# A change to a kernel

A Trainium2 kernel in raw Bass. Each change is traced through the code before it is run; then its result is given, and at the end why.

## The inputs

The reference program's inputs, by name, type and shape:

~~~text
L0_attn_x: float32 [8, 512, 128]
L0_attn_ln_w: float32 [128]
L0_attn_ln_b: float32 [128]
L0_attn_in_proj_w: float32 [128, 512]
L0_attn_conv_w: float32 [256, 4]
L0_attn_conv_b: float32 [256]
L0_attn_x_proj_w: float32 [256, 40]
L0_attn_dt_proj_w: float32 [8, 256]
L0_attn_dt_proj_b: float32 [256]
L0_attn_A_log: float32 [256, 16]
L0_attn_D_param: float32 [256]
L0_attn_out_proj_w: float32 [256, 128]
L0_attn_res_scale: float32 [1]
L0_ffn_router_w: float32 [128, 14]
L0_ffn_rms_w: float32 [14, 128]
L0_ffn_w1: float32 [14, 128, 256]
L0_ffn_w2: float32 [14, 256, 128]
L0_ffn_rms_w_s: float32 [2, 128]
L0_ffn_w1_s: float32 [2, 128, 256]
L0_ffn_w2_s: float32 [2, 256, 128]
L1_attn_w_q: float32 [128, 64]
L1_attn_w_k: float32 [128, 64]
L1_attn_w_v1: float32 [128, 64]
L1_attn_w_v2: float32 [64, 128]
L1_ffn_ln_scale: float32 [128]
L1_ffn_ln_bias: float32 [128]
L1_ffn_gate_w: float32 [8, 128]
L1_ffn_Wg: float32 [8, 128, 256]
L1_ffn_Wu: float32 [8, 128, 256]
L1_ffn_Wd: float32 [8, 256, 128]
L1_ffn_sWg: float32 [128, 256]
L1_ffn_sWu: float32 [128, 256]
L1_ffn_sWd: float32 [256, 128]
~~~

## The kernel

This version passes the check below. Parts that the changes do not touch are left out, as marked.

~~~python
import concourse.bass as bass
from concourse import mybir
from contextlib import ExitStack
def mamba_moe_attention_moe_kernel(nc: bass.Bass, A: dict, out: bass.AP):
    f32 = mybir.dt.float32
    bf16 = mybir.dt.bfloat16
    f32r = mybir.dt.float32r
    i32 = mybir.dt.int32
    ALU = mybir.AluOpType
    ACT = mybir.ActivationFunctionType
    AX = mybir.AxisListType
    P = 128
    NB, L, D = A["L0_attn_x"].shape
    TPB = L // P
    NT = NB * TPB
    NTOK = NB * L
    DI = A["L0_attn_D_param"].shape[0]
    NG = DI // P
    TAPS = A["L0_attn_conv_w"].shape[1]
    PAD = TAPS - 1
    NS = A["L0_attn_A_log"].shape[1]
# ... lines 22 to 26 left out
    HID = A["L0_ffn_w1"].shape[2]
    NH = HID // P
    KD = A["L1_attn_w_q"].shape[1]
    GW = 16
# ... lines 31 to 34 left out
    NEG = -1e30
    R = 512
    CAP = NTOK
# ... lines 38 to 43 stand in the diff
            return ctx.enter_context(nc.sbuf_tensor(name, shape, dt))
        def sem(name):
# ... lines 46 to 51 stand in the diff
        cmask = sb("cmask", [P, P], bf16)
        identb = sb("identb", [P, P], bf16)
        eps = sb("eps", [P, 1])
# ... lines 55 to 65 left out
        sm = sb("sm", [P, 20, NT])
        iot = sb("iot", [P, NT, GW])
        tri = sb("tri", [P, P], bf16)
        ones = sb("ones", [P, P], bf16)
        onehot = sb("onehot", [P, E0 * NT], bf16)
        cum = sb("cum", [P, E0], bf16)
# ... lines 72 to 81 stand in the diff
        vrows = sb("vrows", [10, P])
        rs_sb = sb("rs_sb", [P, 1])
        lnbr = sb("lnbr", [P, P])
# ... lines 85 to 87 left out
        with ExitStack() as early:
            dt = early.enter_context(nc.sbuf_tensor("softplus_dt", [P, NG, NTOK], f32))
            arena = early.enter_context(nc.sbuf_tensor("arena", [P, 40, L], f32))
            sel = early.enter_context(nc.sbuf_tensor("sel", [NS, NS, P], f32))
        ring = arena[:, 16:36, :]
        XW = NB * (PAD + L)
# ... lines 94 to 108 stand in the diff
        x_hi = sb("x_hi", [P, 2, L], f32r)
        x_lo = sb("x_lo", [P, 2, L], f32r)
        h_hi = sb("h_hi", [P, 4, L], f32r)
        h_lo = sb("h_lo", [P, 4, L], f32r)
        hs = sb("hs", [P, 4, L])
# ... lines 114 to 121 stand in the diff
        xnt = ring[:, 14:16, :].rearrange("p j (q d) -> p j q d", d=D)
        gl0 = tail[:, :].rearrange("p (q t e) -> p q t e", t=NT, e=GW)
        SPAN = (2, 1)
        GTS = [n * TPB for n in SPAN]
        NGRS = [NB // n for n in SPAN]
        SCRATCH, FIELD2, FIELD3, MASKS, BELOW = slice(0, 2), 2, 3, slice(4, 6), 6
        ps = [ctx.enter_context(nc.psum_tensor(f"ps{i}", [P, 2, L], f32)) for i in range(4)]
# ... lines 129 to 137 left out
        av, lt, dtr, bc_out = ring[:, 0:4, :], ring[:, 4:8, :], ring[:, 8:8 + NB, :], ring[:, 16:18, :]
# ... lines 139 to 147 left out
        TRN = [ps[2][:, 1, :], ps[3][:, 0, :]]
        RKS = [ps[3][:, 1, :], ps[1][:, 1, :]]
        SCORES = [ps[0][:, 0, :], ps[0][:, 1, :], ps[1][:, 0, :]]
        PT, QV = ps[2][:, 0, :], ps[3][:, 0, :]
# ... lines 152 to 158 stand in the diff
        carried = sem("carried")
        made_pe, made_act = sem("made_pe"), sem("made_act")
        VECS, GATES, CONST, SCALES, SIDES, PRODUCTS = range(1, 7)
        x_in = [sem(f"x_in{k}") for k in range(2)]
        taps_in = sem("taps_in")
        shared_in = sem("shared_in")
        shared_split = sem("shared_split")
        rms_ready = sem("rms_ready")
        zeroed = sem("zeroed")
        stored = sem("stored")
        step = sem("step")
        step_act = sem("step_act")
        step_pool = sem("step_pool")
        phase_done = sem("phase_done")
        def sems(prefix, names):
            return {n: sem(f"{prefix}_{n}") for n in names.split()}
        ln = [sems(f"ln{k}", "mom root " * (k > 1) + "num " * (k > 0) + "norm tr xT") for k in range(4)]
        pre = sems("pre", "wk wk_hi wk_lo x_lo conv xm xp dtr split dtp absd soft dsum dt")
        bc_sent = [sem(f"bc_sent{k}") for k in range(2)]
        bc_got = [sem(f"bc_got{k}") for k in range(2)]
# ... lines 179 to 197 stand in the diff
        def by_halves(t):
            return t.rearrange("p (b d) -> p b d", d=D)
        bc_d = nc.dram_tensor("bc_rows", (BC, NTOK), f32).ap()
# ... lines 201 to 251 left out
        def thrice_unrolled(first, second, third):
            for b in range(NB + 2):
                if b < NB:
                    first(b, b % 2)
                if 1 <= b <= NB:
                    second(b - 1, (b - 1) % 2)
                if b >= 2:
                    third(b - 2, b % 2)
# ... lines 260 to 266 stand in the diff
        def block_of(k, j):
            i = j - SHARED_FIRST[k]
            return i if 0 <= i < NBLK[k] else None
        def batch_at(k, j):
            return j if j < SHARED_FIRST[k] else j - NBLK[k]
        def job_of(k, i):
            return SHARED_FIRST[k] + i
        def start_of(k, j):
            blocks = min(max(j - SHARED_FIRST[k], 0), NBLK[k])
            return (j - blocks) * UNITS[k] + blocks * NH
# ... lines 277 to 281 left out
        def job_from(k, U):
            if not 0 <= U < units(k):
                return None
            j, q = unit(k, U)
            return None if q else j
# ... lines 287 to 291 left out
        def at_least(eng, s, n):
            if n > 0:
                eng.wait_ge(s, n)
        def turn(k, slots, i):
            before = 0 if k == 0 else (NBLK[0] + slots - 1 - i % slots) // slots
            return before + i // slots
# ... lines 298 to 316 left out
        def _(sp):
# ... lines 318 to 321 left out
            for h_ in range(2):
                w = slice(h_ * NT // 2, (h_ + 1) * NT // 2)
                sp.dma_start(x[:, w, :], x_d[:, w, :]).then_inc(x_in[h_], 16)
            for dst, src in smalls[1::2]:
                sp.dma_start(dst, src).then_inc(loaded, 16)
            for b in range(NB):
                sp.wait_ge(pre["split"], b + 1)
                sp.dma_start(bc_d[:, b * L:(b + 1) * L], bc_out[0:BC, b % 2, :]).then_inc(bc_sent[b % 2], 16)
            def bc_rows(b):
                at_least(sp, sc["bb"], dve_terms(NS * (b - 1)))
                at_least(sp, sc["bt"], b - 1)
                sp.dma_start(bc_in[0:NS, b % 2, :], bc_d[0:NS, b * L:(b + 1) * L]).then_inc(bc_got[b % 2], 16)
# ... lines 334 to 340 stand in the diff
            sp.wait_ge(phase_done, ended(3))
            bc_rows(0)
            for G in range(NM // 2):
                b, n_ = 2 * G // NS, 2 * G % NS
                at_least(sp, sc["hc"], item(2 * G - 7))
                src = bc_d[NS + n_:NS + n_ + 2, b * L:(b + 1) * L]
                sp.dma_start(cs[G % 4], src.unsqueeze(0).to_broadcast([P, 2, L])).then_inc(cs_in[G % 4], 16)
# ... lines 348 to 351 left out
            sp.wait_ge(phase_done, ended(4))
            for e in range(E0S):
                sp.dma_start(ws_raw[:, e * HID:(e + 1) * HID], A["L0_ffn_w1_s"][e]).then_inc(shared_in, 16)
                sp.dma_start(by_halves(ws_raw[:, (E0S + e) * HID:(E0S + e + 1) * HID]),
                             A["L0_ffn_w2_s"][e].rearrange("(b p) d -> p b d", p=P)).then_inc(shared_in, 16)
            def experts(k):
                s = mo[k]
# ... lines 359 to 399 stand in the diff
                sp.dma_start(ws_raw[:, c * HID:(c + 1) * HID], A[name]).then_inc(shared_in, 16)
            sp.dma_start(by_halves(ws_raw[:, DOWN]), A["L1_ffn_sWd"].rearrange("(b p) d -> p b d", p=P))\
                .then_inc(shared_in, 16)
            experts(1)
            for c in range(NB):
                sp.wait_ge(combined, NB + c + 1)
                w = slice(c * TPB, (c + 1) * TPB)
                sp.dma_start(out_d[:, w, :], x[:, w, :]).then_inc(stored, 16)
            sp.wait_ge(stored, 16 * NB)
        SHARED_IN = (16 * 2 * E0S, 16 * 2 * E0S + 16 * 3)
        W_IN = (16 * 3, 16 * 3)
        N_SMALL = 16 * len(smalls)
        @block.gpsimd
        def _(pool):
            n = [0]
            def link(ins):
                n[0] += 1
# ... lines 417 to 422 stand in the diff
                                         base=0, pattern=[[-1, P]], channel_multiplier=1))
            link(nc.gpsimd.memset(xT[:, :, 0:PAD], 0.0))
            link(nc.gpsimd.tensor_copy(xT_hi[:, :, 0:PAD], xT[:, :, 0:PAD]))
            link(nc.gpsimd.tensor_copy(xT_lo[:, :, 0:PAD], xT[:, :, 0:PAD]))
            pool.sem_inc(consts, 1)
# ... lines 428 to 433 left out
            link(nc.gpsimd.affine_select(out=sel[:, :, :], in_=sel[:, :, :], compare_op=ALU.not_equal, fill=1.0,
                                         base=0, pattern=[[-1, NS], [0, P]], channel_multiplier=1))
            link(nc.gpsimd.memset(eps[:, :], LN_EPS))
            link(nc.gpsimd.memset(identb[:, :], 0.0))
            link(nc.gpsimd.affine_select(out=identb[:, :], in_=identb[:, :], compare_op=ALU.not_equal, fill=1.0,
                                         base=0, pattern=[[-1, P]], channel_multiplier=1))
            link(nc.gpsimd.memset(cmask[:, :], 0.0))
            link(nc.gpsimd.affine_select(out=cmask[:, :], in_=cmask[:, :], compare_op=ALU.is_ge, fill=NEG,
                                         base=0, pattern=[[-1, P]], channel_multiplier=1))
            link(nc.gpsimd.iota(iot[:, :, :], pattern=[[0, NT], [-1, GW]], base=GW, channel_multiplier=0,
                                allow_small_or_imprecise_dtypes=True))
            link(nc.gpsimd.memset(tri[:, :], 1.0))
            link(nc.gpsimd.affine_select(out=tri[:, :], in_=tri[:, :], compare_op=ALU.is_gt, fill=0.0,
                                         base=0, pattern=[[1, P]], channel_multiplier=-1))
# ... lines 448 to 461 left out
            def output_term(N):
# ... lines 463 to 466 left out
                row = cs[N // 2 % 4][:, N % 2, :]
# ... lines 468 to 479 left out
            def split_weights(src, hi, lo, done):
                link(nc.gpsimd.tensor_copy(hi, src))
                nc.gpsimd.tensor_tensor(lo, src, hi, ALU.subtract).then_inc(done, 1)
            def send(k):
                GT = GTS[k]
                for G in range(NGRS[k]):
                    pool.wait_ge(ln[1 + 2 * k]["norm"], SPAN[k] * (G + 1))
                    pool.wait_ge(gt[k]["slot"], G + 1)
                    for t in range(G * GT, (G + 1) * GT):
                        for q in range(2):
# ... lines 490 to 514 stand in the diff
            link(nc.gpsimd.iota(order[:, :], pattern=[[1, 32]], base=0, channel_multiplier=0,
                                allow_small_or_imprecise_dtypes=True))
            link(nc.gpsimd.tensor_scalar(region[:, :], order[:, 0:E0], float(CAP // P), None, ALU.mult))
            pool.sem_inc(consts, 1)
            pool.wait_ge(shared_in, SHARED_IN[0])
            pool.wait_ge(rms_ready, 1)
            up = ws_raw[:, 0:E0S * HID].rearrange("p (e h) -> p e h", h=HID)
# ... lines 522 to 536 stand in the diff
            def link(ins):
                n[0] += 1
                ins.then_inc(step_act, 1)
                act.wait_ge(step_act, n[0])
            def evacuate(k, banks, scale=None, bias=None):
                s = ln[k]
                act.sem_inc(s["xT"], 2)
                def one(b, j):
                    act.wait_ge(s["tr"], b + 1 + 2)
                    carry(act)
                    dst = xT[:, bass.ds(b, 1), PAD:].rearrange("p o t -> p (o t)")
                    if scale is None:
                        nc.scalar.activation(dst, banks[j], ACT.Copy).then_inc(s["xT"], 1)
# ... lines 550 to 589 left out
            def softplus(b, j):
                act.wait_ge(pre["dtp"], b + 1)
                act.wait_ge(pre["dt"], b + 1 + 2)
                a, own = (t[:, 2 * (j % 2):2 * (j % 2) + 2, :] for t in (av, lt))
# ... lines 594 to 611 left out
            def decay(N):
                b, n_ = N // NS, N % NS
# ... lines 614 to 616 left out
                nc.scalar.activation(a[:, 1, 1:], dt[:, 1, b * L + 1:(b + 1) * L], ACT.Exp,
                                     scale=Aneg[:, 1, n_:n_ + 1]).then_inc(sc["da"], 1)
            def input_term(N):
                b, n_ = N // NS, N % NS
# ... lines 621 to 624 left out
                for q in range(TPB):
                    last = nc.scalar.activation(dbxT[k % 3][:, q, :], uT[b % 2][:, q, :], ACT.Copy,
                                                scale=bT[:, b % 2, q, n_:n_ + 1])
# ... lines 628 to 641 left out
            def copy_gated(b):
                act.wait_ge(po["tr"], b + 1)
                at_least(act, po["o"], b - 1)
                nc.scalar.activation(gy[b % 2], ps[1][:, :, :], ACT.Copy).then_inc(po["gc"], 1)
# ... lines 646 to 652 stand in the diff
                act.wait_ge(ln[1]["tr"], b + 1)
                nc.scalar.activation(xT[:, b, PAD:], TRN[b % 2], ACT.Copy).then_inc(ln[1]["xT"], 1)
# ... lines 655 to 668 left out
            def moe(k):
# ... lines 670 to 672 left out
                def high_x(j):
                    if j >= 2:
                        act.wait_ge(s["h"], start_of(k, j - 1))
                    dst = x_hi[:, j % 2, :]
                    i = block_of(k, j)
                    if i is None:
                        nc.scalar.activation(dst, xT[:, batch_at(k, j), PAD:], ACT.Copy).then_inc(s["xh"], 1)
# ... lines 680 to 690 stand in the diff
                    bank = ps[U % 4 // 2][:, U % 2, :]
                    nc.scalar.activation(hs[:, U % 4, :], bank, ACT.Silu)
                    at_least(act, s["mm2"], U - 3)
                    nc.scalar.activation(h_hi[:, U % 4, :], bank, ACT.Silu).then_inc(s["hi"], 1)
                def silu_gate(U):
                    act.wait_ge(s["g"], U + 1)
                    at_least(act, s["um"], U - 3)
                    nc.scalar.activation(hs[:, U % 4, :], ps[0][:, U % 2, :], ACT.Silu).then_inc(s["sil"], 1)
                def high_h(U):
                    act.wait_ge(s["um"], U + 1)
                    at_least(act, s["mm2"], U - 3)
                    nc.scalar.activation(h_hi[:, U % 4, :], hv[:, U % 2, :], ACT.Copy).then_inc(s["hi"], 1)
                def copy_y(j):
                    act.wait_ge(s["mm2"], start_of(k, j + 1))
                    at_least(act, s["tr"], j - 1)
                    nc.scalar.activation(ya[:, j % 2, :], ps[3][:, 0, :], ACT.Copy).then_inc(s["ye"], 1)
                high_x(0)
                for U in range(units(k) + 3):
                    if U < units(k):
                        (silu_gate if k else silu_twice)(U)
                    if k and 1 <= U <= units(k):
                        high_h(U - 1)
# ... lines 713 to 718 stand in the diff
            barrier(act, 7)
# ... lines 720 to 729 stand in the diff
            def root(k, b):
                act.wait_ge(ln[k]["mom"], b + 1)
                w = slice(b * TPB, (b + 1) * TPB)
                inverse_root(r1[:, w], var[:, w], 1.0 / D, ln[k]["root"])
            def router_root(G):
                act.wait_ge(gt[1]["rz"], G + 1)
                w = slice(G * GTS[1], (G + 1) * GTS[1])
                inverse_root(r2[:, w], t3[:, w], 1.0 / D, gt[1]["root"])
            def scaled_rows(k, b):
                act.wait_ge(ln[k]["num"], b + 1)
                if k == 2:
# ... lines 741 to 747 stand in the diff
                act.wait_ge(ln[k]["tr"], b + 1)
                nc.scalar.activation(xT[:, b, PAD:], RKS[1], ACT.Copy).then_inc(ln[k]["xT"], 1)
            def take_logits(b):
                act.wait_ge(gt[1]["lt"], b + 1)
                w = slice(b * TPB, (b + 1) * TPB)
                nc.scalar.activation(gl0[:, BELOW, w, 0:E1], RKS[1][:, 0:TPB * E1].rearrange("p (t e) -> p t e", e=E1),
                                     ACT.Copy).then_inc(gt[1]["tk"], 1)
            def take_q(b):
                act.wait_ge(at["q"], b + 1)
                nc.scalar.activation(qT[b % 2], QV, ACT.Copy).then_inc(at["qe"], 1)
# ... lines 758 to 809 left out
        def _(dve):
            n = [0]
            def link(ins):
                n[0] += 1
                ins.then_inc(step, 1)
                dve.wait_ge(step, n[0])
# ... lines 816 to 919 left out
            def norm_and_residual(b, j):
                normalise(r2, b, j)
                for q in range(TPB):
                    t = b * TPB + q
                    xt = x[:, bass.ds(t, 1), :].rearrange("p o d -> p (o d)")
# ... lines 925 to 936 left out
            def soft_dt(b, j):
                w = bass.ds(b * L, L)
                dve.wait_ge(pre["soft"], b + 1)
                own = lt[:, 2 * (j % 2):2 * (j % 2) + 2, :]
# ... lines 941 to 992 left out
            def pick_group(k, G):
# ... lines 994 to 996 left out
                Z, F2, F3, M0, M1 = (gl0[:, q, w, 0:E] for q in (BELOW, FIELD2, FIELD3, 4, 5))
# ... lines 998 to 1019 left out
                hot = onehot[:, G * GT * E:(G + 1) * GT * E].rearrange("p (t e) -> p t e", e=E)
                nc.vector.tensor_tensor(hot, M0, M1, ALU.add).then_inc(s["hot"], 1)
            def place_group(k, G):
# ... lines 1023 to 1030 left out
                nc.vector.tensor_copy(slot[:, :, w], sm[:, 10:12, w]).then_inc(s["slot"], 1)
                hot = onehot[:, G * GT * E:(G + 1) * GT * E].rearrange("p (t e) -> p e t", e=E)
                if G == 0:
                    nc.vector.tensor_reduce(cnt[:, 7, 0:E], hot, op=ALU.add, axis=AX.X).then_inc(s["cum"], 1)
# ... lines 1035 to 1039 left out
                    nc.vector.tensor_copy(cum[:, 0:E], cnt[:, 7, 0:E]).then_inc(s["cum"], 1)
# ... lines 1041 to 1065 left out
            def take_counts(k):
                E = EXPERTS[k]
                dve.wait_ge(gt[k]["prefix"], NGRS[k] + 1)
                link(nc.vector.tensor_copy(cnt[:, 3, 0:E], RKS[k][:, 480:480 + E]))
            take_counts(0)
            def lay_out(k):
                E, s = EXPERTS[k], gt[k]
# ... lines 1073 to 1079 stand in the diff
                link(nc.vector.tensor_tensor_scan(ends, zero[:, 0:E], blocks, 0.0, ALU.add, ALU.add))
                past = spare[:, 0:32 * E].rearrange("p (i e) -> p i e", e=E)
                mine = spare[:, 32 * GW:32 * GW + 32 * E].rearrange("p (i e) -> p i e", e=E)
                link(nc.vector.tensor_tensor(past, ends.unsqueeze(1).to_broadcast([P, 32, E]),
                                             order[:, :].unsqueeze(2).to_broadcast([P, 32, E]), ALU.is_le))
                link(nc.vector.tensor_tensor(mine, past, blocks.unsqueeze(1).to_broadcast([P, 32, E]), ALU.mult))
                own, begun, row = cnt[:, 4, :], cnt[:, 5, :], cnt[:, 6, :]
                nc.vector.tensor_reduce(own, past, op=ALU.add, axis=AX.X)
                link(nc.vector.tensor_reduce(begun, mine, op=ALU.add, axis=AX.X))
                link(nc.vector.tensor_tensor(row, order[:, :], begun, ALU.subtract))
# ... lines 1090 to 1117 stand in the diff
                link(nc.vector.reciprocal(gate[:, 0, :], t0))
# ... lines 1119 to 1133 stand in the diff
                    last.then_inc(s["xl"], 1)
                def low_h(U):
                    dve.wait_ge(s["hi"], U + 1)
                    own = hv[:, U % 2, :] if k else hs[:, U % 4, :]
                    nc.vector.tensor_tensor(h_lo[:, U % 4, :], own, h_hi[:, U % 4, :], ALU.subtract)\
                        .then_inc(s["lo"], 1)
                def gate_h(U):
                    dve.wait_ge(s["sil"], U + 1)
                    dve.wait_ge(s["h"], U + 1)
                    at_least(dve, s["lo"], U - 1)
                    nc.vector.tensor_tensor(hv[:, U % 2, :], hs[:, U % 4, :], ps[1][:, U % 2, :], ALU.mult)\
                        .then_inc(s["um"], 1)
                def token_rows(j):
                    dve.wait_ge(s["tr"], j + 1)
                    i = block_of(k, j)
                    if i is None:
                        b = batch_at(k, j)
# ... lines 1151 to 1158 stand in the diff
                for U in range(units(k) + AHEAD[k] + 2):
                    if U < units(k):
                        if k:
                            gate_h(U)
                        else:
# ... lines 1164 to 1169 stand in the diff
                    j = job_until(k, U - 1 - AHEAD[k])
                    if j is not None:
# ... lines 1172 to 1178 stand in the diff
                        last = nc.vector.scalar_tensor_tensor(out=x[:, t, :], in0=yg[:, b, i, q, :],
                                                              scalar=gate[:, q, t:t + 1], in1=x[:, t, :],
                                                              op0=ALU.mult, op1=ALU.add)
                    if q == 0:
                        link(last)
                    else:
                        last.then_inc(combined, 1)
# ... lines 1186 to 1197 left out
                nc.vector.tensor_tensor(t3[:, w], t3[:, w], r1[:, w], ALU.mult).then_inc(gt[1]["rz"], 1)
            def row_max(b, i):
                dve.wait_ge(at["s"], b * TPB + i + 1)
                q = b % 2 * TPB + i
                nc.vector.tensor_reduce(sm[:, 12, q:q + 1], SCORES[(b * TPB + i) % 3][:, 0:(i + 1) * P], op=ALU.max,
                                        axis=AX.X, negate=True).then_inc(at["mx"], 1)
# ... lines 1204 to 1218 left out
            for t in steps_of_attention():
                G = ranked(t)
# ... lines 1221 to 1254 left out
        def _(pe):
            def transposes():
                s = ln[0]
                pe.sem_inc(s["tr"], 2)
# ... lines 1259 to 1278 left out
            def conv(b, j):
                pe.wait_ge(pre["x_lo"], b + 1)
                pe.wait_ge(pre["xm"], b + 1)
                for g in range(NG):
                    for k in range(TAPS):
                        xh, xl = (t[:, bass.ds(b, 1), k:k + L].rearrange("p o t -> p (o t)") for t in (xT_hi, xT_lo))
# ... lines 1285 to 1315 left out
            def token_major_u(b):
# ... lines 1317 to 1324 left out
                for r in range(2):
# ... lines 1326 to 1329 left out
                    for q in range(2):
                        for g in range(NG):
                            at_ = 2 * r + q
# ... lines 1333 to 1344 left out
            def spread(N):
                b, n_ = N // NS, N % NS
# ... lines 1347 to 1384 left out
            def channel_major(b):
                pe.wait_ge(po["gated"], b + 1)
                at_least(pe, po["gc"], b)
                for g in range(NG):
                    for q in range(TPB):
                        at_ = (q % 2) * DI + g * P
                        last = nc.tensor.transpose(ps[1][:, g, q * P:(q + 1) * P], yT[b][:, q // 2, at_:at_ + P],
                                                   ident[:, :])
                last.then_inc(po["tr"], 1)
# ... lines 1394 to 1400 left out
                last.then_inc(po["o"], 1)
            def columns_of(b):
# ... lines 1403 to 1409 stand in the diff
                pe.wait_ge(rms_ready, 1)
                at_least(pe, gt[0]["slot"], b // 2)
                for q in range(TPB):
                    at_ = (b % 2 * TPB + q) * E0
                    last = nc.tensor.matmul(RKS[0][:, at_:at_ + E0], xT[:, b, PAD + q * P:PAD + (q + 1) * P], wr[:, :],
                                            start=True, stop=True)
                last.then_inc(gt[0]["lt"], 1)
            def count_group(k, G):
                E, GT = EXPERTS[k], GTS[k]
                pe.wait_ge(gt[k]["hot"], G + 1)
                hot = onehot[:, G * GT * E:(G + 1) * GT * E]
                at_ = RKS[k][:, 256:256 + GT * E]
# ... lines 1422 to 1431 left out
            def count_all(k):
                E = EXPERTS[k]
# ... lines 1434 to 1462 left out
            def moe(k):
                s = mo[k]
                ahead, look = AHEAD[k], LOOK[k]
                def columns_in(j):
                    i = block_of(k, j)
                    pe.wait_ge(blk_in[i % 3], 16 * (turn(k, 3, i) + 1))
# ... lines 1469 to 1475 stand in the diff
                    i = block_of(k, j)
                    if i is None:
# ... lines 1478 to 1484 stand in the diff
                        pe.wait_ge(s["xl"], j + 1)
                        if block_of(k, j) is not None:
                            pe.wait_ge(s["w"], block_of(k, j) + 1)
                    hi, lo = x_hi[:, j % 2, :], x_lo[:, j % 2, :]
                    if k == 0:
                        at_least(pe, s["hi"], U - 3)
                        three(ps[U % 4 // 2][:, U % 2, :], weights(j, q, 0), hi, lo).then_inc(s["h"], 1)
                    else:
                        at_least(pe, s["sil"], U - 1)
                        three(ps[0][:, U % 2, :], weights(j, q, 0), hi, lo).then_inc(s["g"], 1)
                        at_least(pe, s["um"], U - 1)
                        three(ps[1][:, U % 2, :], weights(j, q, 1), hi, lo).then_inc(s["h"], 1)
# ... lines 1497 to 1531 left out
            nc.tensor.matmul(QV[:, 0:P], wT[0], wT[1], start=True, stop=True)
            nc.tensor.matmul(QV[:, P:2 * P], wT[2], wv2[:, :], start=True, stop=True).then_inc(made_pe, 1)
            pe.wait_ge(made_act, 3)
# ... lines 1535 to 1541 stand in the diff
                pe.wait_ge(ln[2]["xT"], b + 1)
                at_least(pe, at["ve"], b)
# ... lines 1544 to 1550 left out
            def scores_of(b, i):
                n_ = b * TPB + i
# ... lines 1553 to 1580 left out
            for t in steps_of_attention():
                G = ranked(t)
# ... lines 1583 to 1633 left out
~~~

## The check

Each version is built for the chip and then run in the instruction-level simulator with its race detector on. The run must end, and the outputs must be finite and agree with the reference within bounds. A version can fail by a data race, a semaphore race, a deadlock, NaN or inf, wrong values, a read of memory that it has not written, or a refusal by the build. The simulator fills memory that was never written with NaN and refuses most reads of bytes that still belong to an earlier tile. The race detector takes semaphore waits and drains, with what follows from them, as order. Queue order serves between TensorE's matmuls and transposes, except in the row-tile case below; on another engine it does not order a compute instruction's write after an earlier compute instruction's read, whatever the distance. It also counts as data races, when nothing orders them, two engines on one PSUM bank and 32-partition quadrant, reads included; two matmuls from different row tiles of one tiling mode into one bank and quadrant; and two Pool instructions in which different Q7 cores both read or both write the same 16 partitions, the cores being counted from each operand's start partition. A wait on an engine's compute instruction covers its earlier compute instructions. Most reads of SBUF or PSUM bytes last written under another tensor's name are refused, padding included.

## Change 1, to the kernel above

~~~diff
--- before.py
+++ after.py
@@ -38,6 +38,8 @@
     EXPERTS = (E0, E1)
     NBLK = [(2 * NTOK + e * (R - 1)) // R for e in EXPERTS]
     ROWS = P * 576
+    XR = D + 2
+    YROWS = 2 * P + 2 * 2 * NTOK
     ctx = ExitStack()
     with ctx:
         def sb(name, shape, dt=f32):
@@ -46,6 +48,9 @@
             return ctx.enter_context(nc.semaphore(name))
         x = sb("x", [P, NT, D])
         xT = sb("xT", [P, NB, PAD + L])
+        with ExitStack() as during_blocks:
+            wb_hi = during_blocks.enter_context(nc.sbuf_tensor("wb_hi", [P, 4, 3 * HID], f32r))
+            wb_lo = during_blocks.enter_context(nc.sbuf_tensor("wb_lo", [P, 4, 3 * HID], f32r))
         big3 = sb("big3", [P, NG, NTOK])
         xm = big3
         ident = sb("ident", [P, P])
@@ -72,10 +77,9 @@
         region = sb("region", [P, E0], bf16)
         gate = sb("gate", [P, 2, NT])
         slot = sb("slot", [P, 2, NT], i32)
-        back = sb("back", [P, 2, NT], i32)
         table = sb("table", [P, 2, 32], i32)
-        rw = sb("rw", [P, 3])
-        zero = sb("zero", [P, 512])
+        rw = sb("rw", [P, 4])
+        zero = sb("zero", [P, 4 * XR])
         wr = sb("wr", [P, E0])
         gwT = sb("gwT", [P, E1])
         gwr = sb("gwr", [E1, P])
@@ -94,15 +98,16 @@
         with ExitStack() as before_dt:
             c_hi = before_dt.enter_context(nc.sbuf_tensor("conv_hi", [P, XW + TAPS * DI], f32r))
             c_lo = before_dt.enter_context(nc.sbuf_tensor("conv_lo", [P, XW + TAPS * DI], f32r))
-        hx = sb("hx", [P, NT, D])
-        w_raw = sb("w_raw", [P, 3, 3 * HID])
+        hx = sb("hx", [P, NT, XR])
+        hrow, row_id, row_best = hx[:, :, 0:D], hx[:, :, D], hx[:, :, D + 1]
+        late = sb("late", [P, 768])
+        w_raw = sb("w_raw", [P, 4, 3 * HID])
         ws_raw = sb("ws_raw", [P, 4 * HID])
-        wb_hi = sb("wb_hi", [P, 3, 3 * HID], f32r)
-        wb_lo = sb("wb_lo", [P, 3, 3 * HID], f32r)
         ws_hi = sb("ws_hi", [P, 4 * HID], f32r)
         ws_lo = sb("ws_lo", [P, 4 * HID], f32r)
-        x_blk = sb("x_blk", [P, 3, R // P, D])
-        late = sb("late", [P, 768])
+        x_blk = sb("x_blk", [P, 3, R // P, XR])
+        dest = sb("dest", [P, 32, R // P], i32)
+        yb = sb("yb", [P, 4, R // P, D])
         order = late[:, E0 * NT:E0 * NT + 32]
         steps = late[:, E0 * NT + 32:E0 * NT + 32 + NB]
         cnt = late[:, 512:768].rearrange("p (r i) -> p r i", i=32)
@@ -114,8 +119,6 @@
         hv = sb("hv", [P, 2, L])
         ya = sb("ya", [P, 2, L])
         tail = sb("tail", [P, 8 * NT * GW])
-        YB = 2 * R // P * D
-        yb = tail[:, 0:YB].rearrange("p (i q d) -> p i q d", i=2, d=D)
         yg = big3[:, :, :].rearrange("p g t -> p (g t)").rearrange("p (b t q d) -> p b t q d", t=TPB, q=2, d=D)
         cwb = ring[:, 0:DI * TAPS // L, :].rearrange("p r t -> p (r t)").rearrange("p (c k) -> p c k", k=TAPS)
         rows0 = ring[:, 18:20, :].rearrange("p j (q d) -> p j q d", d=D)
@@ -152,7 +155,8 @@
         OUT = [ps[2][:, 1, :], ps[3][:, 1, :]]
         NV = 10
         mu, var, r1, r2, t0, t1, t2, t3, gain, shift = (sm[:, k, :] for k in range(10))
-        top1, top2, best1, best2 = (sm[:, k, :] for k in range(16, 20))
+        top1, top2, best2 = (sm[:, k, :] for k in (16, 17, 19))
+        best1 = row_best
         loaded = sem("loaded")
         consts = sem("consts")
         ZERO, IDENT, MASKED, TABLES = range(1, 5)
@@ -179,19 +183,20 @@
         cs_in = [sem(f"cs_in{k}") for k in range(4)]
         sc = sems("sc", "u bt btc ut utc da dbt dbx bb own scan hc ns y")
         po = sems("po", "z sz gated tr gc o add")
-        gt = [sems(f"gt{k}", "lt hot prefix slot cum table back e1 gate" + " tk rz root" * k) for k in range(2)]
-        mo = [sems(f"mo{k}", "sent xt xh xl w h hi lo mm2 ye tr te " + " g sil um" * k) for k in range(2)]
+        gt = [sems(f"gt{k}", "lt hot prefix slot cum table" + " tk rz root" * k) for k in range(2)]
+        mo = [sems(f"mo{k}", "sent xt xh xl id wh w h hi lo mm2 ye tr te " + " g sil um" * k) for k in range(2)]
         combined = sem("combined")
+        gate_in, gate_exp = sem("gate_in"), sem("gate_exp")
         blk_in = [sem(f"blk_in{i}") for i in range(3)]
-        wt_in = [sem(f"wt_in{i}") for i in range(3)]
-        y_out = [sem(f"y_out{i}") for i in range(2)]
-        got = [sem(f"got{b}") for b in range(NB)]
+        wt_in = [sem(f"wt_in{i}") for i in range(4)]
+        y_out = [sem(f"y_out{i}") for i in range(4)]
+        got = [sem(f"got{b}") for b in range(4)]
         at = sems("at", "q qe v ve s mx p pt pts o add")
         block = ctx.enter_context(nc.Block())
         x_d = A["L0_attn_x"].rearrange("b (k p) d -> p (b k) d", p=P)
         out_d = out.rearrange("b (k p) d -> p (b k) d", p=P)
-        xs = nc.dram_tensor("xs", (ROWS, D), f32).ap()
-        ys = nc.dram_tensor("ys", (NBLK[0] * R, D), f32).ap()
+        xs = nc.dram_tensor("xs", (ROWS, XR), f32).ap()
+        yd = nc.dram_tensor("yd", (YROWS, D), f32).ap()
         W1, W2 = slice(0, HID), slice(HID, 2 * HID)
         UP, DOWN = slice(HID, 2 * HID), slice(2 * HID, 3 * HID)
         W_BLK = (2 * HID, 3 * HID)
@@ -260,7 +265,8 @@
         UNITS = (4, 2)
         AHEAD = (3, 2)
         LOOK = (2, 1)
-        STORE_LAG = 6
+        SEND_LAG = 4
+        Y_OUT = 16 * (R // P)
         def jobs(k):
             return NB + NBLK[k]
         SHARED_FIRST = (4, 4)
@@ -334,7 +340,7 @@
             def clear(k):
                 rows = ROWS // (2 * NB)
                 sp.dma_start(xs[k * rows:(k + 1) * rows, :].rearrange("(p r f) d -> p r (f d)", p=P, f=4),
-                             zero[:, :].unsqueeze(1).to_broadcast([P, rows // (4 * P), 4 * D])).then_inc(zeroed, 16)
+                             zero[:, :].unsqueeze(1).to_broadcast([P, rows // (4 * P), 4 * XR])).then_inc(zeroed, 16)
             for k in range(2):
                 sp.wait_ge(bc_sent[k], 16 * NB // 2)
             sp.wait_ge(consts, ZERO)
@@ -359,41 +365,46 @@
                 names = (("L0_ffn_w1", "L0_ffn_w2"), ("L1_ffn_Wg", "L1_ffn_Wu", "L1_ffn_Wd"))[k]
                 down = len(names) - 1
                 def load_weights(i):
-                    at_least(sp, s["w"], i - 2)
+                    at_least(sp, s["w"], i - 3)
                     if k == 0:
-                        at_least(sp, s["xl"], job_of(k, i - 3) + 1 if i >= 3 else 0)
+                        at_least(sp, s["xl"], job_of(k, i - 4) + 1 if i >= 4 else 0)
                     e = sp.value_load(table[0:1, 0, i:i + 1], min_val=0, max_val=EXPERTS[k] - 1)
                     for c, name in enumerate(names):
-                        dst = w_raw[:, i % 3, c * HID:(c + 1) * HID]
+                        dst = w_raw[:, i % 4, c * HID:(c + 1) * HID]
                         src = A[name][bass.ds(e, 1)]
                         if c < down:
-                            sp.dma_start(dst, src.rearrange("o d h -> d (o h)")).then_inc(wt_in[i % 3], 16)
+                            sp.dma_start(dst, src.rearrange("o d h -> d (o h)")).then_inc(wt_in[i % 4], 16)
                         else:
                             sp.dma_start(by_halves(dst), src.rearrange("o (b p) d -> p (o b) d", p=P))\
-                                .then_inc(wt_in[i % 3], 16)
+                                .then_inc(wt_in[i % 4], 16)
                     if k == 0:
-                        sp.dma_start(rw[:, i % 3:i % 3 + 1], A["L0_ffn_rms_w"][bass.ds(e, 1)].rearrange("o d -> d o"))\
-                            .then_inc(wt_in[i % 3], 16)
+                        sp.dma_start(rw[:, i % 4:i % 4 + 1], A["L0_ffn_rms_w"][bass.ds(e, 1)].rearrange("o d -> d o"))\
+                            .then_inc(wt_in[i % 4], 16)
                 def by_tile(rows):
                     return rows.rearrange("(q p) d -> p q d", p=P)
                 def load_rows(i):
                     at_least(sp, s["xt"], i - 2)
+                    at_least(sp, s["id"], i - 2)
                     r = sp.value_load(table[0:1, 1, i:i + 1], min_val=0, max_val=ROWS - R)
                     sp.dma_start(x_blk[:, i % 3, :, :], by_tile(xs[bass.ds(r, R), :])).then_inc(blk_in[i % 3], 16)
-                def store_rows(i):
-                    sp.wait_ge(s["te"], job_of(k, i) + 1)
-                    sp.dma_start(by_tile(ys[i * R:(i + 1) * R, :]), yb[:, i % 2, :, :]).then_inc(y_out[i % 2], 16)
+                def load_outputs(b):
+                    if b >= 4:
+                        sp.wait_ge(combined, k * NB + b - 3)
+                    first = 2 * P + (k * NB + b) * 2 * L
+                    src = yd[first:first + 2 * L, :].rearrange("(p j) d -> p (j d)", p=P)
+                    sp.dma_start(yg[:, b, :, :, :].rearrange("p t q d -> p (t q d)"), src).then_inc(got[b % 4], 16)
                 sp.wait_ge(gt[k]["table"], 1)
-                for i in range(3):
+                for i in range(4):
                     load_weights(i)
                 sp.wait_ge(s["sent"], 16 * 2 * NT)
-                for i in range(NBLK[k] + STORE_LAG):
-                    if i < NBLK[k]:
-                        load_rows(i)
-                        if i >= 3:
-                            load_weights(i)
-                    if i >= STORE_LAG:
-                        store_rows(i - STORE_LAG)
+                for i in range(NBLK[k]):
+                    load_rows(i)
+                    if i >= 4:
+                        load_weights(i)
+                for i in range(NBLK[k], NBLK[k] + 4):
+                    sp.wait_ge(y_out[i % 4], Y_OUT * turn(k, 4, i))
+                for b in range(NB):
+                    load_outputs(b)
             experts(0)
             sp.wait_ge(phase_done, ended(8))
             for c, name in enumerate(("L1_ffn_sWg", "L1_ffn_sWu")):
@@ -417,6 +428,8 @@
                 ins.then_inc(step_pool, 1)
                 pool.wait_ge(step_pool, n[0])
             link(nc.gpsimd.memset(zero[:, :], 0.0))
+            link(nc.gpsimd.iota(zero[:, :].rearrange("p (f w) -> p f w", w=XR)[:, :, D], pattern=[[0, 4]], base=0,
+                                channel_multiplier=1, allow_small_or_imprecise_dtypes=True))
             pool.sem_inc(consts, 1)
             link(nc.gpsimd.memset(ident[:, :], 0.0))
             link(nc.gpsimd.affine_select(out=ident[:, :], in_=ident[:, :], compare_op=ALU.not_equal, fill=1.0,
@@ -490,25 +503,28 @@
                             pool.indirect_dma_start(
                                 out=xs, out_offset=bass.IndirectOffsetOnAxis(ap=slot[:, q, t:t + 1], axis=0),
                                 in_=hx[:, t, :], in_offset=None).then_inc(mo[k]["sent"], 16)
+            def number_rows(k):
+                link(nc.gpsimd.iota(row_id.rearrange("p (b t) -> p b t", t=TPB), pattern=[[2 * L, NB], [2, TPB]],
+                                    base=2 * P + k * 2 * NTOK, channel_multiplier=2 * TPB,
+                                    allow_small_or_imprecise_dtypes=True))
             def experts(k):
                 s = mo[k]
                 n_ = W_BLK[k]
-                for i in range(NBLK[k]):
-                    pool.wait_ge(wt_in[i % 3], W_IN[k] * (turn(k, 3, i) + 1))
-                    if i >= 3:
-                        pool.wait_ge(s["mm2"], start_of(k, job_of(k, i - 3) + 1))
-                    split_weights(w_raw[:, i % 3, 0:n_], wb_hi[:, i % 3, 0:n_], wb_lo[:, i % 3, 0:n_], s["w"])
-            def fetch(k):
-                pool.wait_ge(gt[k]["back"], 1)
-                for i in range(2):
-                    pool.wait_ge(y_out[i], 16 * turn(k, 2, NBLK[k] + (NBLK[k] + i) % 2))
-                for b in range(NB):
-                    for q in range(2):
-                        for t in range(TPB):
-                            pool.indirect_dma_start(
-                                out=yg[:, b, t, q, :], out_offset=None, in_=ys[0:NBLK[k] * R, :],
-                                in_offset=bass.IndirectOffsetOnAxis(ap=back[:, q, b * TPB + t:b * TPB + t + 1], axis=0))\
-                                .then_inc(got[b], 16)
+                def low_weights(i):
+                    pool.wait_ge(s["wh"], i + 1)
+                    nc.gpsimd.tensor_tensor(wb_lo[:, i % 4, 0:n_], w_raw[:, i % 4, 0:n_], wb_hi[:, i % 4, 0:n_],
+                                            ALU.subtract).then_inc(s["w"], 1)
+                def send_outputs(i):
+                    pool.wait_ge(s["te"], job_of(k, i) + 1)
+                    for q in range(R // P):
+                        pool.indirect_dma_start(
+                            out=yd, out_offset=bass.IndirectOffsetOnAxis(ap=dest[:, i, q:q + 1], axis=0),
+                            in_=yb[:, i % 4, q, :], in_offset=None).then_inc(y_out[i % 4], 16)
+                for i in range(NBLK[k] + SEND_LAG):
+                    if k and i < NBLK[k]:
+                        low_weights(i)
+                    if i >= SEND_LAG:
+                        send_outputs(i - SEND_LAG)
             pool.wait_ge(phase_done, ended(4))
             link(nc.gpsimd.iota(steps[:, :], pattern=[[R, NB]], base=0, channel_multiplier=0,
                                 allow_small_or_imprecise_dtypes=True))
@@ -522,15 +538,16 @@
             link(nc.gpsimd.tensor_tensor(up, up, rmsT[:, E0:E0 + E0S].unsqueeze(2).to_broadcast([P, E0S, HID]),
                                          ALU.mult))
             split_weights(ws_raw[:, :], ws_hi[:, :], ws_lo[:, :], shared_split)
+            number_rows(0)
             pool.wait_ge(zeroed, 16 * 2 * NB)
             send(0)
             experts(0)
-            fetch(0)
             pool.wait_ge(shared_in, SHARED_IN[1])
             split_weights(ws_raw[:, 0:3 * HID], ws_hi[:, 0:3 * HID], ws_lo[:, 0:3 * HID], shared_split)
+            pool.wait_ge(mo[0]["sent"], 16 * 2 * NT)
+            number_rows(1)
             send(1)
             experts(1)
-            fetch(1)
         @block.scalar
         def _(act):
             n = [0]
@@ -646,7 +663,7 @@
             def scale_rows(b):
                 act.wait_ge(ln[1]["num"], b // 2 + 1)
                 for t in range(b * TPB, (b + 1) * TPB):
-                    last = nc.scalar.activation(hx[:, t, :], x[:, t, :], ACT.Identity, scale=r2[:, t:t + 1],
+                    last = nc.scalar.activation(hrow[:, t, :], x[:, t, :], ACT.Identity, scale=r2[:, t:t + 1],
                                                 bias=shift[:, t:t + 1])
                 last.then_inc(ln[1]["norm"], 1)
             def take_routed(b):
@@ -680,11 +697,17 @@
                     else:
                         act.wait_ge(s["xt"], i + 1)
                         if k == 0:
-                            act.wait_ge(wt_in[i % 3], W_IN[k] * (turn(k, 3, i) + 1))
-                            nc.scalar.activation(dst, ps[2][:, i % 2, :], ACT.Copy, scale=rw[:, i % 3:i % 3 + 1])\
+                            act.wait_ge(wt_in[i % 4], W_IN[k] * (turn(k, 4, i) + 1))
+                            nc.scalar.activation(dst, ps[2][:, i % 2, :], ACT.Copy, scale=rw[:, i % 4:i % 4 + 1])\
                                 .then_inc(s["xh"], 1)
                         else:
                             nc.scalar.activation(dst, ps[2][:, i % 2, :], ACT.Copy).then_inc(s["xh"], 1)
+                def high_weights(i):
+                    act.wait_ge(wt_in[i % 4], W_IN[k] * (turn(k, 4, i) + 1))
+                    if i >= 4:
+                        act.wait_ge(s["mm2"], start_of(k, job_of(k, i - 4) + 1))
+                    nc.scalar.activation(wb_hi[:, i % 4, 0:W_BLK[k]], w_raw[:, i % 4, 0:W_BLK[k]], ACT.Copy)\
+                        .then_inc(s["wh"], 1)
                 def silu_twice(U):
                     act.wait_ge(s["h"], U + 1)
                     at_least(act, s["lo"], U - 3)
@@ -713,6 +736,9 @@
                     j = job_from(k, U + LOOK[k] + 1)
                     if j is not None:
                         high_x(j)
+                    j = job_from(k, U + LOOK[k] + 2 + k)
+                    if j is not None and block_of(k, j) is not None:
+                        high_weights(block_of(k, j))
                     j = job_until(k, U - 2)
                     if j is not None:
                         copy_y(j)
@@ -720,10 +746,10 @@
             moe(0)
             barrier(act, 8)
             def weigh(k):
-                act.wait_ge(gt[k]["gate"], 1)
+                act.wait_ge(gate_in, k + 1)
                 nc.scalar.activation(top2, top2, ACT.Exp)
                 Z = gl0[:, BELOW, :, 0:EXPERTS[k]]
-                nc.scalar.activation(Z, Z, ACT.Exp).then_inc(gt[k]["e1"], 1)
+                nc.scalar.activation(Z, Z, ACT.Exp).then_inc(gate_exp, 1)
             def inverse_root(out_, square, scale, done):
                 link(nc.scalar.activation(out_, square, ACT.Ln, scale=scale, bias=eps[:, 0:1]))
                 nc.scalar.activation(out_, out_, ACT.Exp, scale=-0.5).then_inc(done, 1)
@@ -741,7 +767,7 @@
                     at_least(act, ln[2]["tr"], b - 1)
                 for q in range(TPB):
                     t = b * TPB + q
-                    last = nc.scalar.activation(xnt[:, b % 2, q, :] if k == 2 else hx[:, t, :], x[:, t, :],
+                    last = nc.scalar.activation(xnt[:, b % 2, q, :] if k == 2 else hrow[:, t, :], x[:, t, :],
                                                 ACT.Identity, scale=r1[:, t:t + 1], bias=shift[:, t:t + 1])
                 last.then_inc(ln[k]["norm"], 1)
             def take_columns(k, b):
@@ -1073,7 +1099,7 @@
                 have = cnt[:, 3, 0:E]
                 spare = tail[:, 0:2 * NT * GW]
                 full = spare[:, 0:E * NB].rearrange("p (e j) -> p e j", j=NB)
-                blocks, ends, begin = (cnt[:, r, 0:E] for r in range(3))
+                blocks, ends = (cnt[:, r, 0:E] for r in range(2))
                 link(nc.vector.tensor_tensor(full, have.unsqueeze(2).to_broadcast([P, E, NB]),
                                              steps[:, :].unsqueeze(1).to_broadcast([P, E, NB]), ALU.is_gt))
                 link(nc.vector.tensor_reduce(blocks, full, op=ALU.add, axis=AX.X))
@@ -1090,28 +1116,18 @@
                 link(nc.vector.tensor_scalar(row, row, float(R), None, ALU.mult))
                 nc.vector.scalar_tensor_tensor(out=table[:, 1, :], in0=own, scalar=float(CAP), in1=row,
                                                op0=ALU.mult, op1=ALU.add)
+                link(nc.vector.tensor_scalar(cnt[:, 2, :], own, -1.0, float(GW), ALU.mult, ALU.add))
                 nc.vector.tensor_scalar(table[:, 0, :], own, float(E - 1), None, ALU.min).then_inc(s["table"], 1)
-                link(nc.vector.tensor_tensor(begin, ends, blocks, ALU.subtract))
-                link(nc.vector.tensor_scalar(begin, begin, float(R), None, ALU.mult))
-                link(nc.vector.scalar_tensor_tensor(out=begin, in0=order[:, 0:E], scalar=-float(CAP), in1=begin,
-                                                    op0=ALU.mult, op1=ALU.add))
-                moved = gl0[:, SCRATCH, :, 0:E]
-                off = sm[:, 12:14, :]
-                link(nc.vector.tensor_tensor(
-                    moved, gl0[:, MASKS, :, 0:E],
-                    begin.unsqueeze(1).unsqueeze(1).to_broadcast([P, 2, NT, E]), ALU.mult))
-                link(nc.vector.tensor_reduce(off, moved, op=ALU.add, axis=AX.X))
-                nc.vector.tensor_tensor(back[:, :, :], off, sm[:, 10:12, :], ALU.add).then_inc(s["back"], 1)
             def weigh(k, eps):
                 E, s = EXPERTS[k], gt[k]
                 Z = gl0[:, BELOW, :, 0:E]
                 if k == 0:
                     nc.vector.tensor_tensor(top2, top2, gain, ALU.mult)
                     nc.vector.tensor_tensor(Z, Z, gain.unsqueeze(2).to_broadcast([P, NT, E]), ALU.mult)\
-                        .then_inc(s["gate"], 1)
+                        .then_inc(gate_in, 1)
                 else:
-                    dve.sem_inc(s["gate"], 1)
-                dve.wait_ge(s["e1"], 1)
+                    dve.sem_inc(gate_in, 1)
+                dve.wait_ge(gate_exp, k + 1)
                 link(nc.vector.tensor_reduce(t0, Z, op=ALU.add, axis=AX.X))
                 link(nc.vector.scalar_tensor_tensor(out=t0, in0=t0, scalar=eps, in1=top2, op0=ALU.mult, op1=ALU.add))
                 link(nc.vector.tensor_scalar(t0, t0, 1.0, None, ALU.add))
@@ -1119,15 +1135,26 @@
                 link(nc.vector.tensor_tensor(gate[:, 1, :], gate[:, 0, :], top2, ALU.mult))
             def moe(k):
                 s = mo[k]
+                def destinations(i):
+                    dve.wait_ge(blk_in[i % 3], 16 * (turn(k, 3, i) + 1))
+                    nc.vector.scalar_tensor_tensor(out=dest[:, i, :], in0=x_blk[:, i % 3, :, D + 1],
+                                                   scalar=cnt[:, 2, i:i + 1], in1=x_blk[:, i % 3, :, D],
+                                                   op0=ALU.not_equal, op1=ALU.add).then_inc(s["id"], 1)
+                def low_weights(i):
+                    dve.wait_ge(s["wh"], i + 1)
+                    nc.vector.tensor_tensor(wb_lo[:, i % 4, 0:W_BLK[k]], w_raw[:, i % 4, 0:W_BLK[k]],
+                                            wb_hi[:, i % 4, 0:W_BLK[k]], ALU.subtract).then_inc(s["w"], 1)
                 def low_x(j):
+                    i = block_of(k, j)
+                    if i is not None:
+                        destinations(i)
                     dve.wait_ge(s["xh"], j + 1)
                     hi, lo = x_hi[:, j % 2, :], x_lo[:, j % 2, :]
-                    i = block_of(k, j)
                     if i is None:
                         last = nc.vector.tensor_tensor(lo, xT[:, batch_at(k, j), PAD:], hi, ALU.subtract)
                     elif k == 0:
                         last = nc.vector.scalar_tensor_tensor(out=lo, in0=ps[2][:, i % 2, :],
-                                                              scalar=rw[:, i % 3:i % 3 + 1], in1=hi,
+                                                              scalar=rw[:, i % 4:i % 4 + 1], in1=hi,
                                                               op0=ALU.mult, op1=ALU.subtract)
                     else:
                         last = nc.vector.tensor_tensor(lo, ps[2][:, i % 2, :], hi, ALU.subtract)
@@ -1151,8 +1178,8 @@
                         xb = x[:, b * TPB:(b + 1) * TPB, :].rearrange("p t d -> p (t d)")
                         last = nc.vector.tensor_tensor(xb, xb, ps[3][:, 1, :], ALU.add)
                     else:
-                        at_least(dve, y_out[i % 2], 16 * turn(k, 2, i))
-                        last = nc.vector.tensor_copy(yb[:, i % 2, :, :].rearrange("p q d -> p (q d)"), ps[3][:, 1, :])
+                        at_least(dve, y_out[i % 4], Y_OUT * turn(k, 4, i))
+                        last = nc.vector.tensor_copy(yb[:, i % 4, :, :].rearrange("p q d -> p (q d)"), ps[3][:, 1, :])
                     last.then_inc(s["te"], 1)
                 low_x(0)
                 lay_out(k)
@@ -1164,6 +1191,9 @@
                             low_h(U)
                     if k and 1 <= U <= units(k):
                         low_h(U - 1)
+                    j = job_from(k, U + LOOK[k] + 2)
+                    if k == 0 and j is not None and block_of(k, j) is not None:
+                        low_weights(block_of(k, j))
                     j = job_from(k, U + LOOK[k] + 1)
                     if j is not None:
                         low_x(j)
@@ -1172,7 +1202,7 @@
                         token_rows(j)
             def combine(k, b):
                 s = mo[k]
-                dve.wait_ge(got[b], 16 * 2 * TPB * (k + 1))
+                dve.wait_ge(got[b % 4], 16 * (2 * k + b // 4 + 1))
                 for q in range(2):
                     for i in range(TPB):
                         t = b * TPB + i
@@ -1403,7 +1433,7 @@
                 pe.wait_ge(ln[1]["norm"], b + 1)
                 at_least(pe, ln[1]["xT"], b - 1)
                 for q in range(TPB):
-                    last = nc.tensor.transpose(TRN[b % 2][:, q * P:(q + 1) * P], hx[:, b * TPB + q, :], ident[:, :])
+                    last = nc.tensor.transpose(TRN[b % 2][:, q * P:(q + 1) * P], hrow[:, b * TPB + q, :], ident[:, :])
                 last.then_inc(ln[1]["tr"], 1)
             def logits_of(b):
                 pe.wait_ge(ln[1]["xT"], b + 1)
@@ -1469,7 +1499,7 @@
                     if i >= 2:
                         pe.wait_ge(s["xl"], job_of(k, i - 2) + 1)
                     for q in range(R // P):
-                        last = nc.tensor.transpose(ps[2][:, i % 2, q * P:(q + 1) * P], x_blk[:, i % 3, q, :],
+                        last = nc.tensor.transpose(ps[2][:, i % 2, q * P:(q + 1) * P], x_blk[:, i % 3, q, 0:D],
                                                    ident[:, :])
                     last.then_inc(s["xt"], 1)
                 def weights(j, q, part_):
@@ -1478,7 +1508,7 @@
                         at_ = q * P + (part_ * E0S * HID if k == 0 else part_ * HID)
                         return [t[:, at_:at_ + P] for t in (ws_hi, ws_lo)]
                     at_ = part_ * HID + q * P
-                    return [t[:, i % 3, at_:at_ + P] for t in (wb_hi, wb_lo)]
+                    return [t[:, i % 4, at_:at_ + P] for t in (wb_hi, wb_lo)]
                 def up(U):
                     j, q = unit(k, U)
                     if q == 0:
@@ -1535,7 +1565,7 @@
             def columns_from(k, b):
                 pe.wait_ge(ln[k]["norm"], b + 1)
                 for q in range(TPB):
-                    row = xnt[:, b % 2, q, :] if k == 2 else hx[:, b * TPB + q, :]
+                    row = xnt[:, b % 2, q, :] if k == 2 else hrow[:, b * TPB + q, :]
                     last = nc.tensor.transpose(RKS[1][:, q * P:(q + 1) * P], row, ident[:, :])
                 last.then_inc(ln[k]["tr"], 1)
             def load_q(b):
~~~

### Trace

1. Hunks in order.
- `XR = D + 2`, `YROWS = 2*P + 4*NTOK`.
- `wb_hi`, `wb_lo` get four slots inside `during_blocks`, freed just before `big3`.
- `back` goes; `rw` has 4 columns; `zero` is `4*XR` wide.
- `hx` is `XR` wide; `late` moves ahead of `w_raw`; `dest` and `yb` (4 slots) are new.
- `best1` becomes `hx[:, :, D+1]`.
- Semaphores: `id`, `wh`, `gate_in`, `gate_exp`; `wt_in`, `y_out`, `got` four each.
- `yd` replaces `ys`; `clear` widens.
- SP: four weight slots, `load_outputs`, no `store_rows`.
- Pool: iota into `zero`, `number_rows`, `low_weights` (k=1), `send_outputs`; `fetch` goes.
- ACT: `hrow`, `high_weights`. DVE: `destinations`, `low_weights` (k=0), `cnt[:, 2, :]`, `combine` wait. PE: `hrow`, `0:D`, `i % 4`.

2. Sizes. The input shape `[8, 512, 128]` and `R = 512` give L = R = 512, D = 128, TPB = 4. `by_halves` into two-block views and `q * P` units give HID = 256 as the likely value. `got[b % 4]` counting `2*k + b//4 + 1` gives NB = 8, so NT = 32, NTOK = 4096. `ps[1][:, g, :]` gives NG = 2.

3. Aliasing of `wb_*` with `big3`. Each `wb` is 4·768·4 = 12288 B; both take 24576 B. `big3` is 2·4096·4 = 32768 B. The stack is released before `big3` is allocated, so `big3` starts on the same bytes, as `arena` does with later tensors. `yg[b]` is 4·2·128·4 = 4096 B, so b = 0..5 lie over `wb`. Can `load_outputs` overwrite weights that a matmul still reads? SP waits `y_out[i % 4] >= Y_OUT * turn(k, 4, i)` for i = NBLK..NBLK+3. That is every block's scatter; each scatter follows `te`, `tr`, `ye`, `mm2` of its job. With `SHARED_FIRST = 4`, jobs after the blocks use `ws_*` only. The last block's `mm2` therefore precedes the loads.

4. First writes into `wb` for k=0. `high_weights` runs inside ACT's `moe(0)` after `barrier(act, 7)`; the `xm` readers belong to the mamba phases before it. DVE `low_weights` waits `wh`, so it inherits that order. For k=1, ACT writes `wb_hi` over `yg` that `combine(0, b)` read. `wt_in` follows `gt[1]["table"]`, a DVE increment after all `combine(0, ·)`; a wait covers earlier DVE instructions. Every read of `wb` follows a write under the name `wb`, and `yg` reads follow the DMA under `big3`.

5. Weight slots. `load_weights(4)` waits `w >= 1`: the subtract has read `w_raw` slot 0, and it waited `wh`, covering ACT's read. `high_weights(i)` waits `mm2` of the job of block i−4 before rewriting `wb_hi`; `wb_lo` inherits it. `wt_in`: three DMAs per slot use (two weights plus `rw`, or three weights), 48 each, matching `W_IN`; reuse is held behind `w`, so one wait value is met one way. Deadlock? For k=0, `high_weights(0)` is issued at U = start(4) − 4 = 12, DVE `low_weights(0)` at the same U. `load_rows(i)` waits `xt`, `id` of block i−3, `load_weights(i)` waits `w` of i−4: all earlier blocks, none needing later SP work.

6. `zero` iota. Pool writes column D with the partition number, after a linked memset and before `consts` reaches ZERO. Unfilled `xs` rows carry id p < 128 and best 0. `cnt[2] = GW − own`: 16 − own, against `best1` in the `iot` code `GW − e`. For an empty row 0 ≠ 16 − own unless own = 16, so dest is p or p+1, below 2P. Whether `zero` is read elsewhere beyond `0:E` is in left-out lines; column 128 lies beyond E.

7. Row numbering. `row_id = 2P + k·2·NTOK + b·1024 + 2t + 8p`; `load_outputs` reads row `first + 8p + j`, j = 2t + q, into `yg[p, b, t, q]`. Top-1 gives +0, top-2 gives +1. Highest row 256 + 16383 < YROWS = 16640. In layer 1, `xs` still holds layer-0 rows beyond the new counts; their ids point into the k=0 region of `yd`, already read. A stale row with +1 reaches at most its id + 1, still inside that region.

8. Junk rows of `yd`. `send_outputs(i)` issues four indirect DMAs, q = 0..3, with no wait between them. In a partly filled block, empty rows at partition p in q = 2 and q = 3 both target `yd` row p+1; blocks in different slots do likewise. The Trainium skill, DMA: Bandwidth & Descriptors, states that DMAs are ordered only by waiting on the earlier one's completion semaphore, not by sharing a queue. These writes are unordered and collide on real rows. The existing `send` scatters to `xs` hit distinct rows, so it gives no precedent. With 8192 routed rows and NBLK·512 slots, padding is certain, and any expert with fewer than 385 rows in its last block, or any surplus block, has two q sharing rows. This is a write-write race on DRAM unless the detector disregards it.

9. `hx` extra columns. `number_rows(0)` writes `hx[:, :, D]` on Pool after `phase_done ended(4)`, while ACT writes columns 0:D and DVE column D+1: disjoint bytes. `send` waits `norm` and `slot`, the latter covering `best1`. `number_rows(1)` waits `sent` in full. DVE's rewrite of `best1` for k=1 follows `destinations(0)`, which waited `blk_in`, issued after SP's `sent` wait. Whether the `dt` bytes under `hx` at its new extent are live after phase 4 depends on left-out lines; `late` moving up follows `hx`.

10. `dest` and `x_blk`. `destinations(i)` reads `cnt[:, 2, i]`, linked in `lay_out`, which comes right after `low_x(0)` (job 0 is not a block). `load_rows` waits `id` before refilling. Pool reads `dest[:, i]` after `te`, a later DVE increment. For k=1, DVE rewrites `dest[:, i]` after `combine(0)` waited `got`, which follows all `y_out`. Index i < NBLK ≤ 32 holds as for `table`.

11. `yb` and `got`. `token_rows` waits `64·turn` before rewriting a slot. `got[0]`: b=0 → 16, b=4 → 32 issued only after `combined >= 1`; k=1 → 48, 64 after `combined >= 9`. Each value has one meaning. Pool k=1 order: `low_weights(i)` then `send_outputs(i−4)`; `yb` slot reuse at block i needs send i−4, issued after `wh` of i, which precedes `te` of i. No cycle.

12. `gate_in`, `gate_exp`. One increment per k, waits at k+1; the k=1 increment follows DVE's wait on `gate_exp >= 1`. Closed.

13. Space: `wb` leaves 18432 B; `w_raw` +3072, `yb` +8192, `dest` +512, small widenings. Net smaller.

14. Weighing. Slot reuse, aliasing and counts close on printed waits. The open finding is step 8: repeated scatters of padding rows onto `yd` rows 0..128 with no completion wait, present on every schedule from the first partly filled block. The outputs read never include those rows, so values would stay right; the forecast is a data race on DRAM, with a real chance that the detector lets these writes pass.

Verdict before the run: it fails with a data race (chance of passing: 38 in 100).

### Result

The version failed with a data race.

~~~text
RaceCondition: Single-core race (core 0)
WRITE(yd) without proper synchronization with prior op WRITE(yd) that updates y_out1 to 32, but this WRITE only waited on y_out1 >= 0. Both are SDMA packets (numbered per (queue, engine) ring, over the whole run, in the order their producers registered them): prior is packets on SWDGE queue 0 (qPoolDynamic) engines 13,14,15 (#69 on engine 0); current is packets on SWDGE queue 0 (qPoolDynamic) engines 0,1,2,3,4,5 (#70 on engine 0): the two DMAs spray these bytes over their engines differently (or the simulator does not know which engine moves which byte of one of them, as for a DMA transpose, o [cut]
Prior Instruction I-3012 :  PL DMACopy out=[dt.float32@yd_set:[[128, 16640], [1, 128]]] in=[dt.float32@yb_set+640:[[2048, 128], [1, 128]], dt.int32@dest_set+5:[[128, 128], [1, 1]], R[Pool_last_index_3010]] queue=qPoolDynamic mode=Copy oob_is_err=True cce_op=AluOpType.bypass single_packet=False ant_dge_precooked=False  update:S[y_out1]+=16
Current Instruction I-3015 :  PL DMACopy out=[dt.float32@yd_set:[[128, 16640], [1, 128]]] in=[dt.float32@yb_set+768:[[2048, 128], [1, 128]], dt.int32@dest_set+6:[[128, 128], [1, 1]], R[Pool_last_index_3013]] queue=qPoolDynamic mode=Copy oob_is_err=True cce_op=AluOpType.bypass single_packet=False ant_dge_precooked=False  update:S[y_out1]+=16
~~~

## Trying a fix

Step 8 found it. I-3012 is `dest` offset 5, block 1, `q` = 1; I-3015 is offset 6, `q` = 2, issued with only `y_out1 >= 0`. Both hit a padding row. A repair must order every scatter, across blocks too, so Pool waits after each.

~~~diff
--- before.py
+++ after.py
@@ -521,4 +521,5 @@
                             out=yd, out_offset=bass.IndirectOffsetOnAxis(ap=dest[:, i, q:q + 1], axis=0),
                             in_=yb[:, i % 4, q, :], in_offset=None).then_inc(y_out[i % 4], 16)
+                        pool.wait_ge(y_out[i % 4], Y_OUT * turn(k, 4, i) + 16 * (q + 1))
                 for i in range(NBLK[k] + SEND_LAG):
                     if k and i < NBLK[k]:
~~~

Each scatter into `yd` now follows the full completion of the one before, within a block, across slots and across layers. The count is 64 per earlier use of the slot plus 16 per scatter; nothing else raises that semaphore meanwhile, so no deadlock follows. Space is unchanged. Repeated rows inside one scatter stay, carry padding only and are never read. The main risk is a hidden second fault, in layer 1 or in left-out lines. Chance of passing: 82 in 100.

The patched version passed the check.

The run confirms that waits between scatters remove the race, with no fault behind it; the patched version was not run on a chip. "A repair must order every scatter" is false: scatters to disjoint rows need no order, so distinct padding rows would also do. The patch over-orders: it gives up the overlap of the four scatters of a block and of the scatters of successive blocks, and in layer 1 holds Pool before later `low_weights`.

## Why change 1 failed

The rule is from the Trainium skill, DMA: Bandwidth & Descriptors: a wait on the completion semaphore orders two DMA writes, and a shared engine or queue does not. Before the change, `store_rows` gave block i its own rows `i * R` to `(i + 1) * R` of `ys`, padding included, so no two stores of one layer met. In the failing version `load_outputs` starts at row `2 * P`, above the rows that cleared padding reaches, and in layer 1 above the k=0 region, which stale layer-0 rows reach, so on a chip the outputs do not depend on which write lands last.

The trace in hindsight. Step 8 decided it: unwaited scatters of padding onto shared `yd` rows. Its index arithmetic is false. "Empty rows at partition p in q = 2 and q = 3 both target `yd` row p+1": the id is the source partition of `clear`, laid out as `(p r f)`. With NB = 8 a call clears 4608 rows, 36 a partition, so the id is (row mod 4608) // 36 and rows 128 apart differ in id. "Fewer than 385 rows" falls with it: within a block, two adjacent q collide where a group of 36 straddles their boundary and its last row below the boundary is unfilled. Step 14's "from the first partly filled block" is too wide for the same reason: a block whose unfilled rows all lie past its last straddled boundary has no two q that meet.

The failing run settles step 14's doubt: the detector counts these writes. Steps 2, 4, 6 and 9 rested on inferred sizes or left-out lines. The run of the patched version showed no second fault.

To carry over. When a change scatters fixed-size blocks by indirect DMA, compute the destination index of the padding rows too; where it comes from cleared memory, go through the layout of the DMA that cleared it. Check that no two scatters without a completion wait between them reach one row, even a row that is not read.
